# Attention, a gated convolution cell and a ternary feed-forward layer

A Trainium2 kernel in raw Bass, and a series of changes to it. Each change is traced through the code, then its result is given.

The kernel runs three phases in order, `project`, `attend` and `finish`, each a block in which every engine that it uses has its own instruction stream. `project` combines weight matrices, multiplies them with eight column blocks of the input, splits the query and key results into three parts, stores those to DRAM scratch and keeps the values in `v_sb`. `attend` loops over head pairs: a first score product gives row maxima, which are split into three extra operand rows, and a second product feeds the exponential and the product with the values. `finish` divides by the softmax sums, applies the output projection, the convolution gates, the norms and the ternary layer batch by batch. Within each phase, double buffers and counting semaphores, some with starting counts for buffers that begin free, order the hand-overs between engines.

## The inputs

The reference program's inputs, by name, type and shape:

~~~text
x: float32 [4, 1024, 512]
ctx_1024: float32 [4, 2048, 512]
fside_BxSx1_0: float32 [4, 1024, 1]
L0_attn_wq_w: float32 [512, 512]
L0_attn_wq_b: float32 [512]
L0_attn_wk_w: float32 [512, 512]
L0_attn_wk_b: float32 [512]
L0_attn_wv_w: float32 [512, 512]
L0_attn_wv_b: float32 [512]
L0_attn_vq_w: float32 [512, 512]
L0_attn_vq_b: float32 [512]
L0_attn_vk_w: float32 [512, 512]
L0_attn_vk_b: float32 [512]
L0_attn_vv_w: float32 [512, 512]
L0_attn_vv_b: float32 [512]
L0_attn_wo_w: float32 [512, 512]
L0_attn_wo_b: float32 [512]
L0_xattn_weight: float32 [2048, 512, 2]
L0_xattn_bias: float32 [2048]
L0_ffn_ternary_weight: int32 [512, 512]
L0_ffn_bias: float32 [512]
L0_ffn_act_scale: float32 []
~~~

## The kernel

This version passes the check below. Parts that the changes do not touch are left out, as marked.

~~~python
from contextlib import ExitStack
import concourse.bass as bass
from concourse import mybir
from concourse.alu_op_type import AluOpType as ALU
ACT = mybir.ActivationFunctionType
AX_X = mybir.AxisListType.X
F32 = mybir.dt.float32
BF16 = mybir.dt.bfloat16
I32 = mybir.dt.int32
P = 128
B, S, F = 4, 1024, 512
N = B * S
KC = F // P
HEADS, DH = 32, 16
HALF = S // 2
SCALE = 0.25
PARTS = 3
ROWS = 6 * DH
ROWS_SHIFT = ROWS + PARTS
QT = S // P
VW = 2 * DH
EPS = 1e-5
ROUND = 1.5 * 2.0 ** 23
QB = 127.0
FINITE = 3.0e38
DMA = 16
def project(nc, sems, mem, x_t, w_nat, v_t, b_cols, vb_cols, bv_cols, vvb_row, qk_scr, v_sb):
    BLK = N // HALF
    GROUPS = 3 * KC
    BANKS = 6
    with ExitStack() as ctx:
        sb = lambda name, shape, dt: ctx.enter_context(nc.sbuf_tensor(name, shape, dt))
        sem = lambda name: ctx.enter_context(nc.semaphore(name))
# ... lines 34 to 60 left out
        full_free = sem("full_free")
        stored = [sem(f"stored{i}") for i in range(2)]
        bank = mem["banks"]
        with nc.Block() as block:
            @block.sync
            def _(sp):
                for s in range(3):
                    sp.dma_start(wn[s], w_nat[s].rearrange("(c p) f -> p c f", p=P)).then_inc(w_in[s], DMA)
                    sp.dma_start(vt[s], v_t[s].rearrange("(c p) f -> p c f", p=P)).then_inc(w_in[s], DMA)
                for s in range(2):
                    sp.dma_start(bc[s][:], b_cols[s]).then_inc(bias_in, DMA)
                    sp.dma_start(vbc[s][:], vb_cols[s]).then_inc(bias_in, DMA)
                sp.dma_start(bvc[:], bv_cols).then_inc(bias_in, DMA)
                sp.dma_start(vvb[:], vvb_row.broadcast_to([P, F])).then_inc(bias_in, DMA)
                x_v = x_t.rearrange("(c p) n -> p c n", p=P)
                for i in range(2):
                    sp.dma_start(xb[i][:], x_v[:, :, i * HALF:(i + 1) * HALF]).then_inc(x_in[i], DMA)
                def blocks(it, more):
                    for i in range(2):
                        for j in range(2 * KC):
                            sp.wait_ge(full_free, (it * 2 + i) * (2 * KC) + j + 3)
                            sp.dma_start(
                                qk_scr[j // KC, :, (j % KC) * P:(j % KC + 1) * P, bass.ds(it * (2 * HALF) + i * HALF, HALF)]
                                .rearrange("a f n -> f a n"), parts[j % 2][:]).then_inc(stored[j % 2], DMA)
                        if more:
                            sp.wait_ge(proj, (it * 2 + i) * GROUPS + GROUPS)
                            sp.dma_start(xb[i][:], x_v[:, :, bass.ds(it * (2 * HALF) + (i + 2) * HALF, HALF)])\
                                .then_inc(x_in[i], DMA)
                with sp.Fori(0, BLK // 2 - 1) as it:
                    blocks(it, True)
                blocks(BLK // 2 - 1, False)
                for i in range(2):
                    sp.wait_ge(stored[i], DMA * BLK * KC)
            @block.tensor
            def _(pe):
                g = 0
                for s in range(3):
                    pe.wait_ge(w_in[s], 2 * DMA)
                    for mt in range(KC):
                        if g >= BANKS:
                            pe.wait_ge(comb_out, g - BANKS + 1)
                        for kc in range(KC):
                            mm = nc.tensor.matmul(bank[g % BANKS][:], wn[s][:, kc, mt * P:(mt + 1) * P],
                                                  vt[s][:, kc, :], start=(kc == 0), stop=(kc == KC - 1))
                        mm.then_inc(comb, 1)
                        g += 1
                pe.wait_ge(bias_in, 6 * DMA)
                for s in range(2):
                    for mt in range(KC):
                        for kc in range(KC):
                            mm = nc.tensor.matmul(bank[6][:, s * KC + mt:s * KC + mt + 1],
                                                  vt[s][:, kc, mt * P:(mt + 1) * P], bc[s][:, kc:kc + 1],
                                                  start=(kc == 0), stop=(kc == KC - 1))
                mm.then_inc(bias_made, 1)
                pe.wait_ge(bv_made, 1)
                for kc in range(KC):
                    mm = nc.tensor.matmul(bank[7][:], bv_wide[:, kc, :], vt[2][:, kc, :],
                                          start=(kc == 0), stop=(kc == KC - 1))
                mm.then_inc(bias_made, 1)
                pe.wait_ge(comb_out, 3 * KC)
                with pe.Fori(0, BLK // 2) as it:
                    for i in range(2):
                        qk0 = (it * 2 + i) * (2 * KC)
                        v0 = (it * 2 + i) * KC
                        pe.wait_ge(x_in[i], it * DMA + DMA)
                        for j in range(GROUPS):
                            if j < 2:
                                pe.wait_ge(qk_full, qk0 + j + 7)
                            elif j < BANKS:
                                pe.wait_ge(v_out, v0 + j - 1)
                            else:
                                pe.wait_ge(qk_full, qk0 + j - BANKS + 1 + 8)
                            for kc in range(KC):
                                if j < 2 * KC:
                                    mt = j % KC
                                    lhs, rhs = wc[j // KC][:, kc, mt * P:(mt + 1) * P], xb[i][:, kc, :]
                                else:
                                    mt = j - 2 * KC
                                    lhs, rhs = xb[i][:, kc, mt * P:(mt + 1) * P], wc[2][:, kc, :]
                                mm = nc.tensor.matmul(bank[j % BANKS][:], lhs, rhs,
                                                      start=(kc == 0), stop=(kc == KC - 1))
                            mm.then_inc(proj, 1)
            @block.scalar
            def _(act):
                act.sem_inc(qk_full, 8)
                act.wait_ge(bias_out, 2)
                with act.Fori(0, BLK // 2) as it:
                    for i in range(2):
                        for j in range(2 * KC):
                            act.wait_ge(proj, (it * 2 + i) * GROUPS + j + 1)
                            act.wait_ge(full_free, (it * 2 + i) * (2 * KC) + j + 1)
                            nc.scalar.activation(full[j % 2][:], bank[j % BANKS][:], ACT.Identity,
                                                 bias=qk_bias[:, j // KC, j % KC:j % KC + 1]).then_inc(qk_full, 1)
            @block.vector
            def _(dve):
                dve.sem_inc(v_out, 4)
                dve.sem_inc(full_free, 2)
                dve.wait_ge(bias_in, 6 * DMA)
                for kc in range(KC):
                    w = nc.vector.tensor_copy(bv_wide[:, kc, :], bvc[:, kc:kc + 1].broadcast_to([P, P]))
                w.then_inc(bv_made, 1)
                for g in range(3 * KC):
                    dve.wait_ge(comb, g + 1)
                    nc.vector.tensor_copy(wc[g // KC][:, g % KC, :], bank[g % BANKS][:]).then_inc(comb_out, 1)
                dve.wait_ge(bias_made, 2)
                for s in range(2):
                    nc.vector.tensor_tensor(qk_bias[:, s, :], bank[6][:, s * KC:(s + 1) * KC], vbc[s][:],
                                            ALU.add).then_inc(bias_out, 1)
                nc.vector.tensor_tensor(v_bias[:], bank[7][:], vvb[:], ALU.add).then_inc(bias_out, 1)
                dve.wait_ge(bias_out, 3)
                with dve.Fori(0, BLK // 2) as it:
                    for i in range(2):
                        for j in range(2 * KC):
                            n = j % 2
                            dve.wait_ge(qk_full, (it * 2 + i) * (2 * KC) + j + 9)
                            dve.wait_ge(stored[n], ((it * 2 + i) * KC + j // 2) * DMA)
                            s0 = ((it * 2 + i) * (2 * KC) + j) * 3
                            nc.vector.tensor_copy(parts[n][:, 0, :], full[n][:]).then_inc(step, 1)
                            dve.wait_ge(step, s0 + 1)
                            nc.vector.tensor_tensor(rest[n][:], full[n][:], parts[n][:, 0, :],
                                                    ALU.subtract).then_inc(step, 1)
                            dve.wait_ge(step, s0 + 2)
                            nc.vector.tensor_copy(parts[n][:, 1, :], rest[n][:]).then_inc(step, 1)
                            dve.wait_ge(step, s0 + 3)
                            nc.vector.tensor_tensor(parts[n][:, 2, :], rest[n][:], parts[n][:, 1, :],
                                                    ALU.subtract).then_inc(full_free, 1)
                        for j in range(2 * KC, GROUPS):
                            dve.wait_ge(proj, (it * 2 + i) * GROUPS + j + 1)
                            nc.vector.tensor_tensor(
                                v_sb[:, bass.ds(it * (2 * KC) + (i * KC + j - 2 * KC), 1), :].rearrange("p a f -> p (a f)"),
                                bank[j % BANKS][:], v_bias[:], ALU.add).then_inc(v_out, 1)
def attend(nc, mem, qk_scr, v_sb, conv_w, o_scr, d_scr):
    STEPS = QT
    TILES = 4
    with ExitStack() as ctx:
        sb = lambda name, shape, dt: ctx.enter_context(nc.sbuf_tensor(name, shape, dt))
        sem = lambda name: ctx.enter_context(nc.semaphore(name))
# ... lines 198 to 209 left out
        op_in = [[sem(f"op_in{i}{b}") for b in range(B)] for i in range(2)]
        max_in = [[sem(f"max_in{i}{b}") for b in range(B)] for i in range(2)]
        ones = sem("ones")
        v_ready = sem("v_ready")
        s1_full = sem("s1_full")
# ... lines 215 to 220 left out
        pv_out = sem("pv_out")
        waited = sem("waited")
        u_stored = [sem(f"u_stored{i}") for i in range(2)]
        LAST = HEADS // 2 - 1
        def load_op(sp, head, i, b):
# ... lines 226 to 235 left out
        OPS = 9 * DMA
        def store_max(sp, i, b):
            for part in range(PARTS):
                sp.dma_start(qop[i][ROWS + part:ROWS + part + 1, b, :],
                             mparts[i][b][:, part, :]).then_inc(max_in[i][b], DMA)
        MAXES = PARTS * DMA
        with nc.Block() as block:
            @block.sync
            def _(sp):
                for i in range(2):
                    for b in range(B):
                        load_op(sp, i, i, b)
                for tap in range(2):
                    for c in range(KC):
                        sp.dma_start(mem["conv_w"][:, tap, c, :], conv_w[tap, c * P:(c + 1) * P, :])\
                            .then_inc(mem["conv_in"], DMA)
                for b in range(B):
                    sp.wait_ge(split, b + 1)
                    store_max(sp, 0, b)
                def slot(cp, k, more):
                    lo, beta = k // 2, k % 2
                    s = cp * 4 + k
                    if more or lo == 0:
                        for bl in range(2):
                            sp.wait_ge(split, s * 2 + bl + 5)
                            store_max(sp, 1 - lo, 2 * beta + bl)
                    sp.wait_ge(s2_full, s * (STEPS * TILES) + STEPS * TILES)
                    if more:
                        for bl in range(2):
                            load_op(sp, cp * 2 + lo + 2, lo, 2 * beta + bl)
                    sp.wait_ge(pv_out, s + 3)
                    bo = 2 * lo + beta
                    for bl in range(2):
                        for scr, first in ((o_scr, 0), (d_scr, DH)):
                            for qp in range(2):
                                p0 = 64 * bl + 32 * qp + first
                                sp.dma_start(scr[bo, bl, bass.ds(cp * 32 + qp * DH, DH), :],
                                             u[k % 2][p0:p0 + DH, :]).then_inc(u_stored[k % 2], DMA)
                with sp.Fori(0, LAST) as cp:
                    for k in range(4):
                        slot(cp, k, True)
                for k in range(4):
                    slot(LAST, k, False)
                for i in range(2):
                    sp.wait_ge(u_stored[i], HEADS * 8 * DMA)
            U_STORE = 8 * DMA
            @block.tensor
            def _(pe):
                def s1_unit(i, b, t, n, first=False):
                    if not first:
                        pe.wait_ge(maxed, n - 1)
                    for h in range(2):
                        mm = nc.tensor.matmul(s1_bank[t % 2][:, h * HALF:(h + 1) * HALF],
                                              qop[i][0:ROWS, b, t:S:QT], kop[i][0:ROWS, b, h * HALF:(h + 1) * HALF],
                                              start=True, stop=True)
                    mm.then_inc(s1_full, 1)
                pe.wait_ge(ones, 6)
                for b in range(B):
                    pe.wait_ge(op_in[0][b], OPS)
                    for t in range(QT):
                        s1_unit(0, b, t, b * QT + t, first=(b == 0 and t < 2))
                def pv(S_idx, k, kt):
                    pe.wait_ge(exp_done, S_idx * 4 + 6)
                    for bl in range(2):
                        for qp in range(2):
                            j = 2 * bl + qp
                            mm = nc.tensor.matmul(pv_bank[k % 2][32 * j:32 * j + 32, :],
                                                  vop[k // 2][:, (2 * (k % 2) + bl) * QT + kt, :],
                                                  probs[kt % 2][:, j, :], start=(kt == 0), stop=(kt == QT - 1))
                    mm.then_inc(pv_step, 1)
                def slot(cp, k, more):
                    lo, beta = k // 2, k % 2
                    s = cp * 4 + k
                    for bl in range(2):
                        b = 2 * beta + bl
                        pe.wait_ge(max_in[lo][b], (cp + 1) * MAXES)
                        if more or lo == 0:
                            pe.wait_ge(op_in[1 - lo][b], (cp + 1 + lo) * OPS)
                    for kt in range(STEPS):
                        for j in range(TILES):
                            bl, qp = j // 2, j % 2
                            b = 2 * beta + bl
                            pe.wait_ge(exp_done, s * (4 * STEPS) + kt * 4 + j + 1)
                            mm = nc.tensor.matmul(s2_bank[j % 2][:], kop[lo][:, b, kt * P:(kt + 1) * P],
                                                  qop[lo][:, b, qp * HALF:(qp + 1) * HALF], start=True, stop=True)
                            mm.then_inc(s2_full, 1)
                            if j % 2 == 0 and (more or lo == 0):
                                n = kt * 2 + j // 2
                                s1_unit(1 - lo, 2 * beta + n // QT, n % QT, s * 16 + n + 32)
                        if kt > 0:
                            pv(s * STEPS + (kt - 1), k, kt - 1)
                        elif k > 0:
                            pv(s * STEPS - 1, k - 1, STEPS - 1)
                        if kt == 0:
                            if beta == 0:
                                pe.wait_ge(v_ready, cp * 2 + lo + 1)
                            pe.wait_ge(pv_out, s + 1)
                    if k == 3:
                        pv(s * STEPS + (STEPS - 1), k, STEPS - 1)
                with pe.Fori(0, LAST) as cp:
                    for k in range(4):
                        slot(cp, k, True)
                for k in range(4):
                    slot(LAST, k, False)
            @block.scalar
            def _(act):
                act.sem_inc(exp_done, 2)
                act.sem_inc(pv_out, 2)
                def evacuate(cp, k):
                    s = cp * 4 + k
                    act.wait_ge(pv_step, s * STEPS + STEPS + 2)
                    act.wait_ge(u_stored[k % 2], (cp * 2 + k // 2) * U_STORE)
                    nc.scalar.copy(u[k % 2][:], pv_bank[k % 2][:]).then_inc(pv_out, 1)
                def slots(cp):
                    for k in range(4):
                        for kt in range(STEPS):
                            n = cp * (4 * STEPS) + k * STEPS + kt
                            act.wait_ge(pv_step, n + 1)
                            for j in range(TILES):
                                act.wait_ge(s2_full, n * 4 + j + 1)
                                nc.scalar.activation(probs[kt % 2][:, j, :], s2_bank[j % 2][:], ACT.Exp,
                                                     scale=SCALE).then_inc(exp_done, 1)
                            if kt == 1 and k > 0:
                                evacuate(cp, k - 1)
                    evacuate(cp, 3)
                with act.Fori(0, HEADS // 2) as cp:
                    slots(cp)
            @block.vector
            def _(dve):
                dve.sem_inc(pv_step, 2)
                nc.vector.memset(vop[0][:, :, DH:VW], 1.0).then_inc(ones, 1)
                nc.vector.memset(vop[1][:, :, DH:VW], 1.0).then_inc(ones, 1)
                for i in range(2):
                    nc.vector.memset(kop[i][ROWS:ROWS_SHIFT, :, :], 1.0).then_inc(ones, 2)
                def maxima(b, t, n):
                    dve.wait_ge(s1_full, n + 1)
                    nc.vector.tensor_reduce(mx[b][:, t:t + 1], s1_bank[t % 2][:], AX_X, ALU.max,
                                            negate=True).then_inc(maxed, 1)
                for b in range(B):
                    for t in range(QT):
                        maxima(b, t, b * QT + t)
                def slot(cp, k):
                    s = cp * 4 + k
                    for n in range(16):
                        b = 2 * (k % 2) + n // QT
                        if n % QT == 0:
                            dve.wait_ge(split, s * 2 + n // QT + 1)
                        maxima(b, n % QT, s * 16 + n + 32)
                with dve.Fori(0, LAST) as cp:
                    for k in range(4):
                        slot(cp, k)
                for k in range(2):
                    slot(LAST, k)
            @block.gpsimd
            def _(pool):
                def values(head, i):
                    pool.sem_inc(waited, 1)
                    nc.gpsimd.tensor_copy(vop[i][:, :, 0:DH], v_sb[:, :, bass.ds(head * DH, DH)]).then_inc(v_ready, 1)
                def split_max(i, b, n, stored):
                    pool.wait_ge(maxed, n * QT + QT)
                    if stored is not None:
                        pool.wait_ge(max_in[i][b], stored)
                    pool.sem_inc(waited, 1)
                    m, r, out = mx[b], mrest[b], mparts[i][b]
                    nc.gpsimd.tensor_copy(out[:, 0, :], m[:]).then_inc(split_step, 1)
                    pool.wait_ge(split_step, n * 3 + 1)
                    nc.gpsimd.tensor_tensor(r[:], m[:], out[:, 0, :], ALU.subtract).then_inc(split_step, 1)
                    pool.wait_ge(split_step, n * 3 + 2)
                    pool.sem_inc(waited, 1)
                    nc.gpsimd.tensor_copy(out[:, 1, :], r[:]).then_inc(split_step, 1)
                    pool.wait_ge(split_step, n * 3 + 3)
                    nc.gpsimd.tensor_tensor(out[:, 2, :], r[:], out[:, 1, :], ALU.subtract).then_inc(split, 1)
                values(0, 0)
                for b in range(B):
                    split_max(0, b, b, None)
                def slot(cp, k):
                    lo, beta = k // 2, k % 2
                    s = cp * 4 + k
                    if beta == 0:
                        pool.wait_ge(pv_step, s * STEPS + 2)
                        values(cp * 2 + lo + 1, 1 - lo)
                    for bl in range(2):
                        split_max(1 - lo, 2 * beta + bl, s * 2 + bl + 4, (cp + lo) * MAXES)
                with pool.Fori(0, LAST) as cp:
                    for k in range(4):
                        slot(cp, k)
                for k in range(2):
                    slot(LAST, k)
class Steps:
    def __init__(self, engine, sem):
        self.engine, self.sem, self.base, self.n = engine, sem, 0, 0
    def done(self, instruction):
        instruction.then_inc(self.sem, 1)
        self.n += 1
        self.engine.wait_ge(self.sem, self.base + self.n)
def finish(nc, mem, o_scr, d_scr, x_nat, ctx_in, wo_t, wo_b, conv_b, z0, tern_t, ffn_b, act_scale, out):
    TT = S // P
    GATES = (0, 2, 3, 1)
    CONVS = 4 * KC
    CHUNKS = 2 * KC
    NORMS = 3 * TT
    ROWS_PER = 2 * TT
    with ExitStack() as ctx:
        sb = lambda name, shape, dt: ctx.enter_context(nc.sbuf_tensor(name, shape, dt))
        sem = lambda name: ctx.enter_context(nc.semaphore(name))
# ... lines 441 to 447 left out
        z0s = sb("z0s", [P, B, TT], F32)
        cb = sb("conv_bias", [P, CONVS], F32)
        x1 = sb("x1", [P, TT, F + 1], F32)
        y = sb("y", [P, F], F32)
        cin = [sb(f"ctx{g}", [P, F], F32) for g in range(4)]
        gin = [sb(f"gate_in{g}", [P, F], F32) for g in range(4)]
        gate = [sb(f"gate{g}", [P, F], F32) for g in range(4)]
        cell = sb("cell", [P, F], F32)
# ... lines 456 to 461 left out
        wt = sb("tern", [P, KC, F], BF16)
        ones = sb("ones_sq", [P, P], BF16)
        ident = sb("ident", [P, P], BF16)
        sc = sb("scale", [P, 6], F32)
# ... lines 466 to 483 left out
        conv_full = sem("conv_full")
        gate_in = sem("gate_in")
        gate_out = sem("gate_out")
        cell_made = sem("cell_made")
        tanh_made = sem("tanh_made")
        h_made = sem("h_made")
        x2_made = sem("x2_made")
        xi_made = sem("xi_made")
# ... lines 492 to 494 left out
        yo_made = sem("yo_made")
        stored = [sem(f"out_stored{i}") for i in range(2)]
        var_made = sem("var_made")
        veps_made = sem("veps_made")
        rstd_made = sem("rstd_made")
        const_made = sem("const_made")
        tern_made = sem("tern_made")
        link = sem("link")
        waited = sem("waited")
        def conv_norm(b):
            return b * NORMS + TT
        def wo_norm(b):
            return b * NORMS + 2 * TT
        def ffn_norm(b, more):
            return b * NORMS + (3 * TT if more else 2 * TT)
# ... lines 510 to 513 left out
        with nc.Block() as block:
            @block.sync
            def _(sp):
# ... lines 517 to 528 left out
                def load_x(b, t):
                    sp.dma_start(xw[t % 2][:], x_nat[bass.ds(b, 1), t * P:(t + 1) * P, :]
                                 .rearrange("a p f -> p (a f)")).then_inc(x_in[t % 2], DMA)
                def load_ctx(b, m, g):
                    row = (GATES[g] * KC + m) * P
                    sp.dma_start(cin[g][:], ctx_in[bass.ds(b, 1), row:row + P, :]
# ... lines 535 to 540 left out
                for g in range(4):
                    load_ctx(0, 0, g)
                for t in range(TT):
                    if t >= 2:
                        sp.wait_ge(row_out, t - 1)
                    load_x(0, t)
                def batch(b, more):
                    for m in range(1, KC + more):
                        if m == 1 and more:
                            sp.wait_ge(row_full, b * ROWS_PER + TT)
                            load_o(b + 1)
                        if more:
                            for n in (2 * m - 2, 2 * m - 1):
                                sp.wait_ge(o_norm, b * CHUNKS + n + CHUNKS - 1)
                                load_d(b + 1, n)
                        for g in range(4):
                            sp.wait_ge(gate_in, b * CONVS + (m - 1) * 4 + g + 5)
                            load_ctx(b + m // KC, m % KC, g)
                    if more:
                        for t in range(TT):
                            sp.wait_ge(row_out, wo_row(b) + (t - 1 if t >= 2 else 0))
                            load_x(b + 1, t)
                    for t in range(TT):
                        sp.wait_ge(yo_made, b * TT + t + 1)
                        sp.dma_start(out[bass.ds(b, 1), t * P:(t + 1) * P, :].rearrange("a p f -> p (a f)"),
                                     yo[t % 2][:]).then_inc(stored[t % 2], DMA)
                with sp.Fori(0, B - 1) as b:
                    batch(b, True)
                batch(B - 1, False)
                for i in range(2):
                    sp.wait_ge(stored[i], B * TT // 2 * DMA)
            @block.gpsimd
            def _(pool):
                nc.gpsimd.memset(power[:], -0.5).then_inc(const_made, 1)
                nc.gpsimd.memset(eps[:], EPS).then_inc(const_made, 1)
                nc.gpsimd.memset(ones[:], 1.0).then_inc(const_made, 1)
                pool.wait_ge(const_made, 3)
                nc.gpsimd.affine_select(out=ident[:], in_=ones[:], compare_op=ALU.is_equal, fill=0.0,
                                        base=0, pattern=[[-1, P]], channel_multiplier=1).then_inc(const_made, 1)
                pool.wait_ge(const_in, 7 * DMA)
                def inv_std(n):
                    pool.wait_ge(var_made, n + 1)
                    nc.gpsimd.tensor_tensor(veps[:], mv[:, 1:2], eps[:], ALU.add).then_inc(veps_made, 1)
                    pool.wait_ge(veps_made, n + 1)
                    nc.gpsimd.tensor_tensor(rstd[:], veps[:], power[:], ALU.pow).then_inc(rstd_made, 1)
                def wo_stage(b, norm):
                    pool.sem_inc(waited, 1)
                    nc.gpsimd.tensor_copy(x1[:, :, 0:1], z0s[:, bass.ds(b, 1), :].rearrange("p a t -> p t a"))\
                        .then_inc(pad_made, 1)
                    for t in range(TT):
                        pool.wait_ge(x_in[t % 2], b * (TT // 2 * DMA) + (t // 2 + 1) * DMA)
                        nc.gpsimd.tensor_tensor(xw[t % 2][:], xw[t % 2][:], wob[:], ALU.add).then_inc(xw_made, 1)
                        inv_std(norm + t)
                def batch(b, more):
                    for t in range(TT):
                        inv_std(conv_norm(b) + t)
                    if more:
                        pool.wait_ge(x2_made, b * TT + TT)
                        wo_stage(b + 1, wo_norm(b))
                    for t in range(TT):
                        pool.wait_ge(xi_made, b * TT + TT)
                        nc.gpsimd.tensor_tensor(x2[:, t, :], x2[:, t, :], ffb[:], ALU.add).then_inc(x2b_made, 1)
                        inv_std(ffn_norm(b, more) + t)
                wo_stage(0, 0)
                with pool.Fori(0, B - 1) as b:
                    batch(b, True)
                batch(B - 1, False)
            @block.scalar
            def _(act):
                act.sem_inc(gate_out, 4)
                act.sem_inc(tp_out, 2)
                act.wait_ge(const_in, 7 * DMA)
                def batch(b):
                    for m in range(KC):
                        cells = b * KC + m
                        act.wait_ge(h_made, cells)
                        for g in range(4):
                            act.wait_ge(gate_in, cells * 4 + g + 5)
                            col = GATES[g] * KC + m
                            nc.scalar.activation(gate[g][:], gin[g][:], ACT.Tanh if g == 1 else ACT.Sigmoid,
                                                 bias=cb[:, col:col + 1]).then_inc(gate_out, 1)
                        act.wait_ge(cell_made, cells + 1)
                        nc.scalar.activation(tc[:], cell[:], ACT.Tanh).then_inc(tanh_made, 1)
                def ffn(b, more):
                    for t in range(TT):
                        act.wait_ge(tp_full, b * TT + t + 1)
                        if t >= 2:
                            act.wait_ge(row_full, ffn_row(b, more) + t - 1)
                        nc.scalar.copy(xit[t % 2][:].rearrange("p c n -> p (c n)"),
                                       bank[6 + t % 2].bitcast(BF16)[:, 0:F]).then_inc(tp_out, 1)
                with act.Fori(0, B - 1) as b:
                    batch(b)
                    ffn(b, True)
                batch(B - 1)
                ffn(B - 1, False)
            @block.tensor
            def _(pe):
                def conv(b):
                    pe.wait_ge(pad_made, b + 1)
                    pe.wait_ge(x1_made, b * TT + KC)
                    for m in range(KC):
                        for g in range(4):
                            pe.wait_ge(gate_in, b * CONVS + m * 4 + g + 1)
                            c0 = (GATES[g] * KC + m) * P
                            for tap in range(2):
                                for kc in range(KC):
                                    mm = nc.tensor.matmul(bank[2 + g], cw[:, tap, kc, c0:c0 + P],
                                                          x1[:, kc, tap:tap + F],
                                                          start=(tap == 0 and kc == 0), stop=(tap == 1 and kc == KC - 1))
                            mm.then_inc(conv_full, 1)
                def wo_stage(b, row, first=False):
                    for t in range(TT):
                        if t % KC == 0:
                            pe.wait_ge(o_norm, b * CHUNKS + (t // KC + 1) * KC)
                        if not (first and t < 2):
                            pe.wait_ge(row_out, row + t - 1)
                        for kc in range(KC):
                            mm = nc.tensor.matmul(bank[t % 2], ot[t // KC][:, kc, (t % KC) * P:(t % KC + 1) * P],
                                                  wo[:, kc, :], start=(kc == 0), stop=(kc == KC - 1))
                        mm.then_inc(row_full, 1)
                def turn(b, t):
                    pe.wait_ge(tp_out, b * TT + t + 1)
                    for kc in range(KC):
                        mm = nc.tensor.transpose(bank[6 + t % 2].bitcast(BF16)[:, kc * P:(kc + 1) * P],
                                                 xi[:, t, kc * P:(kc + 1) * P], ident[:])
                    mm.then_inc(tp_full, 1)
                def ffn(b, more):
                    pe.wait_ge(xi_made, b * TT + TT)
                    turn(b, 0)
                    for t in range(TT):
                        if t < TT - 1:
                            turn(b, t + 1)
                        pe.wait_ge(tp_out, b * TT + t + 3)
                        pe.wait_ge(row_out, ffn_row(b, more) + t - 1)
                        for kc in range(KC):
                            mm = nc.tensor.matmul(bank[t % 2], xit[t % 2][:, kc, :], wt[:, kc, :],
                                                  start=(kc == 0), stop=(kc == KC - 1))
                        mm.then_inc(row_full, 1)
                pe.wait_ge(const_in, 7 * DMA)
                pe.wait_ge(mem["conv_in"], 2 * KC * DMA)
                wo_stage(0, 0, True)
                pe.wait_ge(const_made, 4)
                pe.wait_ge(tern_made, 1)
                with pe.Fori(0, B - 1) as b:
                    conv(b)
                    wo_stage(b + 1, wo_row(b))
                    ffn(b, True)
                conv(B - 1)
                ffn(B - 1, False)
            @block.vector
            def _(dve):
                V = nc.vector
                steps = Steps(dve, link)
                dve.sem_inc(gate_in, 4)
                dve.wait_ge(const_in, 7 * DMA)
                steps.done(V.tensor_scalar(sc[:, 1:2], sc[:, 0:1], 1e-5, None, ALU.max))
                steps.done(V.reciprocal(sc[:, 2:3], sc[:, 1:2]))
                steps.done(V.tensor_scalar(sc[:, 3:4], sc[:, 1:2], FINITE, None, ALU.min))
                steps.done(V.tensor_tensor(sc[:, 4:5], sc[:, 0:1], sc[:, 0:1], ALU.is_equal))
                steps.done(V.tensor_tensor(sc[:, 5:6], sc[:, 3:4], sc[:, 4:5], ALU.mult))
                V.tensor_scalar(wt[:], wi[:], -1.0, None, ALU.add).then_inc(tern_made, 1)
                def norm(dst, n, made):
                    steps.done(V.bn_stats(stats[:], y[:]))
                    dve.sem_inc(waited, 1)
                    V.bn_aggr(mv[:], stats[:]).then_inc(var_made, 1)
                    dve.wait_ge(var_made, n + 1)
                    dve.wait_ge(rstd_made, n + 1)
                    V.tensor_scalar(dst, y[:], mv[:, 0:1], rstd[:, 0:1], ALU.subtract, ALU.mult).then_inc(made, 1)
                def divide(b, n):
                    i, kc = n // KC, n % KC
                    if kc == 0:
                        dve.wait_ge(o_in[i], b * DMA + DMA)
                    dve.wait_ge(d_in[n % 2], b * (CHUNKS // 2 * DMA) + (n // 2 + 1) * DMA)
                    steps.done(V.reciprocal(den[n % 2][:], den[n % 2][:]))
                    V.tensor_tensor(ot[i][:, kc, :], ot[i][:, kc, :], den[n % 2][:], ALU.mult).then_inc(o_norm, 1)
# ... lines 716 to 721 left out
                def conv(b, more):
                    for m in range(KC):
                        cells = b * KC + m
                        for g in range(4):
                            dve.wait_ge(conv_full, cells * 4 + g + 1)
                            dve.wait_ge(c_in[g], cells * DMA + DMA)
                            dve.wait_ge(gate_out, cells * 4 + g + 1)
                            V.tensor_tensor(gin[g][:], bank[2 + g], cin[g][:], ALU.add).then_inc(gate_in, 1)
                            if g == 1 and more:
                                divide(b + 1, 2 * m)
                        if more:
                            divide(b + 1, 2 * m + 1)
                        dve.wait_ge(gate_out, cells * 4 + 8)
                        V.tensor_tensor(gate[0][:], gate[0][:], gate[1][:], ALU.mult)
                        steps.done(V.tensor_tensor(gate[2][:], gate[2][:], x1[:, KC + m, 0:F], ALU.mult))
                        V.tensor_tensor(cell[:], gate[0][:], gate[2][:], ALU.add).then_inc(cell_made, 1)
                        dve.wait_ge(cell_made, cells + 1)
                        steps.done(V.tensor_tensor(y[:], cell[:], x1[:, KC + m, 1:F + 1], ALU.add))
                        n = b * TT + 2 * m
                        norm(x2[:, KC + m, :], conv_norm(b) + 2 * m, x2_made)
                        quantise(b, KC + m, n)
                        dve.wait_ge(tanh_made, cells + 1)
                        V.tensor_tensor(gate[3][:], gate[3][:], tc[:], ALU.mult).then_inc(h_made, 1)
                        dve.wait_ge(h_made, cells + 1)
                        steps.done(V.tensor_tensor(y[:], gate[3][:], x1[:, m, 1:F + 1], ALU.add))
                        norm(x2[:, m, :], conv_norm(b) + 2 * m + 1, x2_made)
                        quantise(b, m, n + 1)
                def wo_stage(b, row, norm0):
                    for t in range(TT):
                        dve.wait_ge(row_full, row + t + 1)
                        dve.wait_ge(xw_made, b * TT + t + 1)
                        V.tensor_tensor(y[:], bank[t % 2], xw[t % 2][:], ALU.add).then_inc(row_out, 1)
                        dve.wait_ge(row_out, row + t + 1)
                        norm(x1[:, t, 1:F + 1], norm0 + t, x1_made)
                        dve.wait_ge(x1_made, b * TT + t + 1)
                def ffn(b, more):
                    row = ffn_row(b, more)
                    for t in range(TT):
                        dve.wait_ge(row_full, row + t + 1)
                        dve.wait_ge(x2b_made, b * TT + t + 1)
                        V.scalar_tensor_tensor(out=y[:], in0=bank[t % 2], scalar=sc[:, 5:6], in1=x2[:, t, :],
                                               op0=ALU.mult, op1=ALU.add).then_inc(row_out, 1)
                        dve.wait_ge(row_out, row + t + 1)
                        dve.wait_ge(stored[t % 2], b * (TT // 2 * DMA) + (t // 2) * DMA)
                        norm(yo[t % 2][:], ffn_norm(b, more) + t, yo_made)
                        dve.wait_ge(yo_made, b * TT + t + 1)
                for n in range(CHUNKS):
                    divide(0, n)
                wo_stage(0, 0, 0)
                begun = steps.n
                per = CHUNKS + 3 * KC + 3 * TT + 2 * TT
                with dve.Fori(0, B - 1) as b:
                    steps.base, steps.n = b * per + begun, 0
                    conv(b, True)
                    wo_stage(b + 1, wo_row(b), wo_norm(b))
# ... lines 777 to 781 left out
_INS = ["x", "x_t", "wq", "wk", "wv", "vq_t", "vk_t", "vv_t", "wq_b", "wk_b", "wv_b", "vq_b", "vk_b", "vv_b",
        "wo_t", "wo_b", "conv_w", "conv_b", "z0", "ctx", "tern_t", "ffn_b", "act_scale"]
def build(nc, a, out):
    scr = lambda name, shape, dt: nc.dram_tensor(name, shape, dt, kind="Internal").ap()
# ... lines 786 to 788 left out
    with ExitStack() as ctx:
        pair = [ctx.enter_context(nc.psum_tensor(f"psum{i}", [P, 2 * HALF], F32)) for i in range(4)]
        mem = {
            "conv_w": ctx.enter_context(nc.sbuf_tensor("conv_w_sb", [P, 2, KC, 4 * F], F32)),
            "pair": pair,
            "banks": [pair[i // 2][:, (i % 2) * HALF:(i % 2 + 1) * HALF] for i in range(8)],
            "conv_in": ctx.enter_context(nc.semaphore("conv_in")),
        }
        with nc.sbuf_tensor("values", [P, N // P, F], F32) as v_sb:
# ... lines 798 to 802 left out
def kernel(**inputs):
# ... lines 804 to 807 left out
    L = "L0_attn_"
# ... lines 809 to 826 left out
    for name in _INS:
        v = np.ascontiguousarray(arrays[name])
        given[f"in_{name}_dram"] = v
        aps[name] = nc.dram_tensor(f"in_{name}_dram", v.shape, mybir.dt.from_np(v.dtype), kind="ExternalInput").ap()
    out = nc.dram_tensor("out_0_dram", (B, S, F), F32, kind="ExternalOutput").ap()
# ... lines 832 to 835 left out
~~~

## The check

Each version is built for the chip and then run in the instruction-level simulator with its race detector on. The run must end, and the outputs must be finite and agree with the reference within bounds. A version can fail by a data race (a PSUM bank conflict among them), a semaphore race, a deadlock, NaN or inf, wrong values, a read of memory that it has not written, or a refusal by the build. The simulator fills memory that was never written with NaN and refuses most reads of bytes that still belong to an earlier tile.

## Change 1, to the kernel above

~~~diff
--- before.py
+++ after.py
@@ -609,6 +609,7 @@
             def _(act):
                 act.sem_inc(gate_out, 4)
                 act.sem_inc(tp_out, 2)
+                act.sem_inc(h_made, 1)
                 act.wait_ge(const_in, 7 * DMA)
                 def batch(b):
                     for m in range(KC):
~~~

The change has the scalar engine add one to `h_made` at the start of its block in `finish`, and leaves every wait on `h_made` as it was. Two things are to be checked: whether `act.wait_ge(h_made, cells)` keeps the activations off `gate[3]` until the previous cell's product with `tc` is done, and whether `dve.wait_ge(h_made, cells + 1)` orders that product before the add into `y`.

`h_made` gets one count from each product `V.tensor_tensor(gate[3][:], gate[3][:], tc[:], ALU.mult).then_inc(h_made, 1)`. With the added increment it holds one plus the finished products. Before cell c the scalar engine asks for c, which c - 1 products now meet, so this wait no longer covers the product of cell c - 1. The wait on `gate_in` for g = 3 still stands ahead of the write to `gate[3]`; its add is issued by the vector engine after that product.

At cell 0 the vector engine passes `dve.wait_ge(tanh_made, cells + 1)`. The scalar engine issues that tanh after its own `act.sem_inc(h_made, 1)`, so `h_made` is already 1. The product is then issued, and `dve.wait_ge(h_made, cells + 1)` asks for 1, which needs nothing from the product.

The add into `y` therefore reads `gate[3]` directly behind the instruction that writes it. The Trainium skill, page "VectorE: DVE Perf Modes", says that the pipeline drain does not make such a same-engine read safe without a semaphore. The read races with the write.

Verdict: it fails with a data race.

Result: the version failed with a data race.

~~~text
RaceCondition: Single-core race (core 0)
READ(gate3) without proper synchronization with prior op WRITE(gate3) which is DVE instruction #1408, but this READ is only synchronized with DVE instructions through #1407.
Prior Instruction I-7062 : DVE TensorTensor wait:S[tanh_made]>=R[DVE_tmp_7026] out=[dt.float32@gate3_set:[[512, 128], [1, 512]]] in=[dt.float32@gate3_set:[[512, 128], [1, 512]], dt.float32@tanh_cell_set:[[512, 128], [1, 512]]] op=AluOpType.mult  update:S[h_made]++1
Current Instruction I-7064 : DVE TensorTensor wait:S[h_made]>=R[DVE_tmp_7026] out=[dt.float32@y_set:[[512, 128], [1, 512]]] in=[dt.float32@gate3_set:[[512, 128], [1, 512]], dt.float32@x1_set+1:[[4104, 128], [1, 512]]] op=AluOpType.add  update:S[link]++1
~~~

## Change 2, to the kernel above

~~~diff
--- before.py
+++ after.py
@@ -90,7 +90,7 @@
                     blocks(it, True)
                 blocks(BLK // 2 - 1, False)
                 for i in range(2):
-                    sp.wait_ge(stored[i], DMA * BLK * KC)
+                    sp.wait_ge(stored[i], DMA * (BLK * KC + 1))
             @block.tensor
             def _(pe):
                 g = 0
@@ -155,6 +155,8 @@
             def _(dve):
                 dve.sem_inc(v_out, 4)
                 dve.sem_inc(full_free, 2)
+                for n in range(2):
+                    dve.sem_inc(stored[n], DMA)
                 dve.wait_ge(bias_in, 6 * DMA)
                 for kc in range(KC):
                     w = nc.vector.tensor_copy(bv_wide[:, kc, :], bvc[:, kc:kc + 1].broadcast_to([P, P]))
@@ -173,7 +175,7 @@
                         for j in range(2 * KC):
                             n = j % 2
                             dve.wait_ge(qk_full, (it * 2 + i) * (2 * KC) + j + 9)
-                            dve.wait_ge(stored[n], ((it * 2 + i) * KC + j // 2) * DMA)
+                            dve.wait_ge(stored[n], ((it * 2 + i) * KC + j // 2 + 1) * DMA)
                             s0 = ((it * 2 + i) * (2 * KC) + j) * 3
                             nc.vector.tensor_copy(parts[n][:, 0, :], full[n][:]).then_inc(step, 1)
                             dve.wait_ge(step, s0 + 1)
@@ -277,7 +279,7 @@
                 for k in range(4):
                     slot(LAST, k, False)
                 for i in range(2):
-                    sp.wait_ge(u_stored[i], HEADS * 8 * DMA)
+                    sp.wait_ge(u_stored[i], HEADS * 8 * DMA + DMA)
             U_STORE = 8 * DMA
             @block.tensor
             def _(pe):
@@ -308,7 +310,7 @@
                     s = cp * 4 + k
                     for bl in range(2):
                         b = 2 * beta + bl
-                        pe.wait_ge(max_in[lo][b], (cp + 1) * MAXES)
+                        pe.wait_ge(max_in[lo][b], (cp + 1) * MAXES + DMA)
                         if more or lo == 0:
                             pe.wait_ge(op_in[1 - lo][b], (cp + 1 + lo) * OPS)
                     for kt in range(STEPS):
@@ -341,10 +343,12 @@
             def _(act):
                 act.sem_inc(exp_done, 2)
                 act.sem_inc(pv_out, 2)
+                for i in range(2):
+                    act.sem_inc(u_stored[i], DMA)
                 def evacuate(cp, k):
                     s = cp * 4 + k
                     act.wait_ge(pv_step, s * STEPS + STEPS + 2)
-                    act.wait_ge(u_stored[k % 2], (cp * 2 + k // 2) * U_STORE)
+                    act.wait_ge(u_stored[k % 2], (cp * 2 + k // 2) * U_STORE + DMA)
                     nc.scalar.copy(u[k % 2][:], pv_bank[k % 2][:]).then_inc(pv_out, 1)
                 def slots(cp):
                     for k in range(4):
@@ -405,6 +409,9 @@
                     nc.gpsimd.tensor_copy(out[:, 1, :], r[:]).then_inc(split_step, 1)
                     pool.wait_ge(split_step, n * 3 + 3)
                     nc.gpsimd.tensor_tensor(out[:, 2, :], r[:], out[:, 1, :], ALU.subtract).then_inc(split, 1)
+                for b in range(B):
+                    for i in range(2):
+                        pool.sem_inc(max_in[i][b], DMA)
                 values(0, 0)
                 for b in range(B):
                     split_max(0, b, b, None)
@@ -415,7 +422,7 @@
                         pool.wait_ge(pv_step, s * STEPS + 2)
                         values(cp * 2 + lo + 1, 1 - lo)
                     for bl in range(2):
-                        split_max(1 - lo, 2 * beta + bl, s * 2 + bl + 4, (cp + lo) * MAXES)
+                        split_max(1 - lo, 2 * beta + bl, s * 2 + bl + 4, (cp + lo) * MAXES + DMA)
                 with pool.Fori(0, LAST) as cp:
                     for k in range(4):
                         slot(cp, k)
@@ -568,7 +575,7 @@
                     batch(b, True)
                 batch(B - 1, False)
                 for i in range(2):
-                    sp.wait_ge(stored[i], B * TT // 2 * DMA)
+                    sp.wait_ge(stored[i], B * TT // 2 * DMA + DMA)
             @block.gpsimd
             def _(pool):
                 nc.gpsimd.memset(power[:], -0.5).then_inc(const_made, 1)
@@ -609,11 +616,12 @@
             def _(act):
                 act.sem_inc(gate_out, 4)
                 act.sem_inc(tp_out, 2)
+                act.sem_inc(h_made, 1)
                 act.wait_ge(const_in, 7 * DMA)
                 def batch(b):
                     for m in range(KC):
                         cells = b * KC + m
-                        act.wait_ge(h_made, cells)
+                        act.wait_ge(h_made, cells + 1)
                         for g in range(4):
                             act.wait_ge(gate_in, cells * 4 + g + 5)
                             col = GATES[g] * KC + m
@@ -692,6 +700,8 @@
                 V = nc.vector
                 steps = Steps(dve, link)
                 dve.sem_inc(gate_in, 4)
+                for i in range(2):
+                    dve.sem_inc(stored[i], DMA)
                 dve.wait_ge(const_in, 7 * DMA)
                 steps.done(V.tensor_scalar(sc[:, 1:2], sc[:, 0:1], 1e-5, None, ALU.max))
                 steps.done(V.reciprocal(sc[:, 2:3], sc[:, 1:2]))
@@ -742,7 +752,7 @@
                         quantise(b, KC + m, n)
                         dve.wait_ge(tanh_made, cells + 1)
                         V.tensor_tensor(gate[3][:], gate[3][:], tc[:], ALU.mult).then_inc(h_made, 1)
-                        dve.wait_ge(h_made, cells + 1)
+                        dve.wait_ge(h_made, cells + 2)
                         steps.done(V.tensor_tensor(y[:], gate[3][:], x1[:, m, 1:F + 1], ALU.add))
                         norm(x2[:, m, :], conv_norm(b) + 2 * m + 1, x2_made)
                         quantise(b, m, n + 1)
@@ -762,7 +772,7 @@
                         V.scalar_tensor_tensor(out=y[:], in0=bank[t % 2], scalar=sc[:, 5:6], in1=x2[:, t, :],
                                                op0=ALU.mult, op1=ALU.add).then_inc(row_out, 1)
                         dve.wait_ge(row_out, row + t + 1)
-                        dve.wait_ge(stored[t % 2], b * (TT // 2 * DMA) + (t // 2) * DMA)
+                        dve.wait_ge(stored[t % 2], b * (TT // 2 * DMA) + (t // 2 + 1) * DMA)
                         norm(yo[t % 2][:], ffn_norm(b, more) + t, yo_made)
                         dve.wait_ge(yo_made, b * TT + t + 1)
                 for n in range(CHUNKS):
~~~

The change gives `u_stored`, `max_in`, `h_made` and both sets of `stored` a starting increment from a compute engine, and raises waits on them by that amount. Two things are to be checked: whether every wait on `max_in[i][b]` counts the starting `DMA` plus whole groups of `MAXES`, and whether the scalar engine's increment of `h_made` lands before any wait that counts it is used to order `gate[3]`.

Pool adds 16 to each `max_in[i][b]` ahead of `values(0, 0)`, and one `store_max` adds `MAXES` = 48. For `i` = 0 there is a prologue group and one per trip but the last from slots with `lo` = 1; for `i` = 1 there is one per trip from slots with `lo` = 0. In trip `cp` the tensor engine needs `cp` + 1 groups and asks for that many times 48, plus 16. Pool rewrites `mparts[1 - lo][b]` after `cp + lo` groups and asks for `(cp + lo) * MAXES + DMA`. Each threshold is the whole sum added so far, so no part of it can meet the wait.

`act.sem_inc(h_made, 1)` precedes every cell on the scalar engine. A product needs the tanh of its cell, so at `act.wait_ge(h_made, cells + 1)` only `cells` products exist, and all must be finished. The vector engine's `cells + 2` is one plus `cells + 1` products, including the current one.

The final waits also match their totals: 16 + 512 = 528 in `project`, 16 + 4096 on `u_stored`, and 16 + 256 in `finish`. The buffer waits on `u_stored` and `stored` rise by the same 16.

Verdict: it passes the check.

Result: the version passed the check.

## Change 3, to the kernel above

~~~diff
--- before.py
+++ after.py
@@ -584,7 +584,6 @@
                     pool.wait_ge(veps_made, n + 1)
                     nc.gpsimd.tensor_tensor(rstd[:], veps[:], power[:], ALU.pow).then_inc(rstd_made, 1)
                 def wo_stage(b, norm):
-                    pool.sem_inc(waited, 1)
                     nc.gpsimd.tensor_copy(x1[:, :, 0:1], z0s[:, bass.ds(b, 1), :].rearrange("p a t -> p t a"))\
                         .then_inc(pad_made, 1)
                     for t in range(TT):
@@ -679,7 +678,7 @@
                 pe.wait_ge(const_in, 7 * DMA)
                 pe.wait_ge(mem["conv_in"], 2 * KC * DMA)
                 wo_stage(0, 0, True)
-                pe.wait_ge(const_made, 4)
+                pe.wait_ge(const_made, 3)
                 pe.wait_ge(tern_made, 1)
                 with pe.Fori(0, B - 1) as b:
                     conv(b)
@@ -701,7 +700,6 @@
                 V.tensor_scalar(wt[:], wi[:], -1.0, None, ALU.add).then_inc(tern_made, 1)
                 def norm(dst, n, made):
                     steps.done(V.bn_stats(stats[:], y[:]))
-                    dve.sem_inc(waited, 1)
                     V.bn_aggr(mv[:], stats[:]).then_inc(var_made, 1)
                     dve.wait_ge(var_made, n + 1)
                     dve.wait_ge(rstd_made, n + 1)
~~~

The change removes two increments of `waited` in `finish`, one on the Pool engine and one on the vector engine, and lowers the tensor engine's wait on `const_made` from 4 to 3. Two things are to be checked: whether `V.bn_aggr` and the copy into `x1`, which followed those increments, build and start behind the waits ahead of them, and whether `ident` is complete before `turn` reads it.

In `norm`, `steps.done(V.bn_stats(stats[:], y[:]))` ends in a wait on `link`, and `V.bn_aggr(mv[:], stats[:])` is now the next instruction on that engine. The Pool copy into `x1[:, :, 0:1]` follows `pool.wait_ge(const_in, 7 * DMA)` for batch 0 and `pool.wait_ge(x2_made, b * TT + TT)` in the loop. A wait directly ahead of an instruction is a form the kernel already builds: `pool.wait_ge(veps_made, n + 1)` ahead of a `tensor_tensor`, `dve.wait_ge(step, s0 + 2)` ahead of a `tensor_copy`. Both instructions stay behind the same waits.

`const_made` gets three counts from the memsets and a fourth from `affine_select`, which writes `ident`, so 3 alone does not cover `ident`. Before any `turn`, the tensor engine runs `conv`, whose `pe.wait_ge(pad_made, b + 1)` needs the copy into `x1`. Pool issues that copy behind `affine_select`.

The Trainium skill, page "GPSIMD Engine Reference", says that each core starts an instruction after finishing its share of the one before, and that completion takes all eight cores. The first count on `pad_made` therefore proves `ident` written, and `conv(b)` precedes `ffn(b, more)` in every trip.

Verdict: it passes the check.

Result: the version passed the check.
